# Order of the early partial output sums in the windowed GNN kernel's hand-made schedule

A Trainium2 kernel in Tile, reviewed for correctness before it was run.

## The reference

~~~python
import numpy as np
import jax
import jax.numpy as jnp
def _softmax(x, axis=-1):
    return jax.nn.softmax(x, axis=axis)
def _gelu(x):
    return jax.nn.gelu(x, approximate=True)
def _silu(x):
    return jax.nn.silu(x)
def _sigmoid(x):
    return jax.nn.sigmoid(x)
def _layernorm(x, axis=-1, eps=1e-05):
    m = jnp.mean(x, axis=axis, keepdims=True)
    v = jnp.var(x, axis=axis, keepdims=True)
    return (x - m) / jnp.sqrt(v + eps)
def _scatter_add(tgt, idx, src, axis=0):
    return tgt.at[idx].add(src)
def _segment_sum(src, seg, n):
    return jax.ops.segment_sum(src, seg, n)
kernel_name = 'mk_gnn_resnorm_d1_gnn_r8_2b60a8'
def setup_inputs(seed: int=0):
    np.random.seed(seed)
    _w = jnp.asarray
    def _rec_inputs():
        import jax
        import jax.numpy as jnp
        _gk = jax.random.key(seed)
        x = -8.776e-05 + 1 * jax.random.normal(jax.random.fold_in(_gk, 1), (1250, 512), jnp.float32)
        src = jax.random.randint(jax.random.fold_in(_gk, 2), (40000,), 0, 1250, jnp.int32)
        dst = jax.random.randint(jax.random.fold_in(_gk, 3), (40000,), 0, 1250, jnp.int32)
        _o = jnp.argsort(dst, stable=True)
        src = src[_o]
        dst = dst[_o]
        edge_attr_3 = -0.000369394 + 0.57735 * jax.random.normal(jax.random.fold_in(_gk, 11), (40000, 3), jnp.float32)
        edge_weight = jax.random.uniform(jax.random.fold_in(_gk, 13), (40000,), jnp.float32, 0.0, 1.39999)
        return (x, src, dst, edge_attr_3, edge_weight)
    x, src, dst, edge_attr_3, edge_weight = _rec_inputs()
    def _L0_gnn_setup():
        import jax, jax.numpy as jnp
        import numpy as np
        N_NODES = 1250
        N_EDGES = 20000
        R_CUT = 1.4415
        N_RBF = 20
        def silu(x):
            return x * jax.nn.sigmoid(x)
        def _painn_block(x, edge_index, edge_attr1, edge_attr2, W1, b1, W2, b2, W3, b3, U, V, Wu1, bu1, Wu2, bu2):
            src, dst = (edge_index[0], edge_index[1])
            E = src.shape[0]
            x_j = x[src]
            v_j = x_j[:, :384].reshape(E, 128, 3)
            s_j = x_j[:, 384:]
            s_j = silu(s_j @ W1 + b1) @ W3 + b3
            r = edge_attr2[:, None]
            n = jnp.arange(1, N_RBF + 1, dtype=x.dtype)
            rbf = jnp.sqrt(2.0 / R_CUT) * jnp.sin(n * jnp.pi * r / R_CUT) / r
            cutoff = 0.5 * (jnp.cos(jnp.pi * r / R_CUT) + 1.0) * (r < R_CUT)
            edge_basis = rbf * cutoff @ W2 + b2
            split = s_j * edge_basis
            s1, s2, s3 = (split[:, :128], split[:, 128:256], split[:, 256:])
            v_msg = v_j * s1[:, :, None] + s3[:, :, None] * edge_attr1[:, None, :]
            msg = jnp.concatenate([v_msg.reshape(E, 384), s2], axis=1)
            x = x + jax.ops.segment_sum(msg, dst, num_segments=N_NODES)
            x_j = x[src]
            v = x_j[:, :384].reshape(E, 3, 128)
            v = v @ U
            v_V = v @ V
            v = v.reshape(E, 128, 3)
            v_V = v_V.reshape(E, 128, 3)
            norm = jnp.linalg.norm(v_V, axis=2)
            s = x_j[:, 384:]
            h = silu(jnp.concatenate([norm, s], axis=1) @ Wu1 + bu1) @ Wu2 + bu2
            s1, s2, s3 = (h[:, :128], h[:, 128:256], h[:, 256:])
            v = v * s1[:, :, None]
            dot = jnp.einsum('ijk,ijk->ij', v, v_V)
            scal = dot + s3
            msg = jnp.concatenate([v.reshape(E, 384), scal], axis=1)
            x = x + jax.ops.segment_sum(msg, dst, num_segments=N_NODES)
            return x
        key = jax.random.key(seed)
        ks = jax.random.split(key, 12)
        x = jax.random.normal(ks[0], (N_NODES, 512), jnp.float32)
        edge_index = jax.random.randint(ks[1], (2, N_EDGES), 0, N_NODES, dtype=jnp.int64)
        ea1 = jax.random.normal(ks[2], (N_EDGES, 3), jnp.float32)
        edge_attr1 = ea1 / jnp.linalg.norm(ea1, axis=1, keepdims=True)
        edge_attr2 = jax.random.uniform(ks[3], (N_EDGES,), jnp.float32) * 1.3 + 0.1
        def lin(k, fi, fo):
            return (jax.random.normal(k, (fi, fo), jnp.float32) / np.sqrt(fi)).astype(jnp.float32)
        return {'x': x, 'edge_index': edge_index, 'edge_attr1': edge_attr1, 'edge_attr2': edge_attr2, 'W1': lin(ks[4], 128, 128), 'b1': jnp.zeros(128, jnp.float32), 'W2': lin(ks[5], 20, 384), 'b2': jnp.zeros(384, jnp.float32), 'W3': lin(ks[6], 128, 384), 'b3': jnp.zeros(384, jnp.float32), 'U': lin(ks[7], 128, 128), 'V': lin(ks[8], 128, 128), 'Wu1': lin(ks[9], 256, 128), 'bu1': jnp.zeros(128, jnp.float32), 'Wu2': lin(ks[10], 128, 384), 'bu2': jnp.zeros(384, jnp.float32)}
    _L0_gnn_all = _L0_gnn_setup()
    _L0_gnn_in = {k: v for k, v in _L0_gnn_all.items() if k in ('W1', 'b1', 'W2', 'b2', 'W3', 'b3', 'U', 'V', 'Wu1', 'bu1', 'Wu2', 'bu2')}
    del _L0_gnn_all
    return {'x': x, 'src': src, 'dst': dst, 'edge_attr_3': edge_attr_3, 'edge_weight': edge_weight, 'L0_gnn_W1': _L0_gnn_in['W1'], 'L0_gnn_b1': _L0_gnn_in['b1'], 'L0_gnn_W2': _L0_gnn_in['W2'], 'L0_gnn_b2': _L0_gnn_in['b2'], 'L0_gnn_W3': _L0_gnn_in['W3'], 'L0_gnn_b3': _L0_gnn_in['b3'], 'L0_gnn_U': _L0_gnn_in['U'], 'L0_gnn_V': _L0_gnn_in['V'], 'L0_gnn_Wu1': _L0_gnn_in['Wu1'], 'L0_gnn_bu1': _L0_gnn_in['bu1'], 'L0_gnn_Wu2': _L0_gnn_in['Wu2'], 'L0_gnn_bu2': _L0_gnn_in['bu2']}
def reference(x, src, dst, edge_attr_3, edge_weight, L0_gnn_W1, L0_gnn_b1, L0_gnn_W2, L0_gnn_b2, L0_gnn_W3, L0_gnn_b3, L0_gnn_U, L0_gnn_V, L0_gnn_Wu1, L0_gnn_bu1, L0_gnn_Wu2, L0_gnn_bu2):
    import jax
    import jax.numpy as jnp
    def _L0_gnn_ref(x, edge_index, edge_attr1, edge_attr2, W1, b1, W2, b2, W3, b3, U, V, Wu1, bu1, Wu2, bu2):
        import jax, jax.numpy as jnp
        import numpy as np
        N_NODES = 1250
        N_EDGES = 20000
        R_CUT = 1.4415
        N_RBF = 20
        def silu(x):
            return x * jax.nn.sigmoid(x)
        def _painn_block(x, edge_index, edge_attr1, edge_attr2, W1, b1, W2, b2, W3, b3, U, V, Wu1, bu1, Wu2, bu2):
            src, dst = (edge_index[0], edge_index[1])
            E = src.shape[0]
            x_j = x[src]
            v_j = x_j[:, :384].reshape(E, 128, 3)
            s_j = x_j[:, 384:]
            s_j = silu(s_j @ W1 + b1) @ W3 + b3
            r = edge_attr2[:, None]
            n = jnp.arange(1, N_RBF + 1, dtype=x.dtype)
            rbf = jnp.sqrt(2.0 / R_CUT) * jnp.sin(n * jnp.pi * r / R_CUT) / r
            cutoff = 0.5 * (jnp.cos(jnp.pi * r / R_CUT) + 1.0) * (r < R_CUT)
            edge_basis = rbf * cutoff @ W2 + b2
            split = s_j * edge_basis
            s1, s2, s3 = (split[:, :128], split[:, 128:256], split[:, 256:])
            v_msg = v_j * s1[:, :, None] + s3[:, :, None] * edge_attr1[:, None, :]
            msg = jnp.concatenate([v_msg.reshape(E, 384), s2], axis=1)
            x = x + jax.ops.segment_sum(msg, dst, num_segments=N_NODES)
            x_j = x[src]
            v = x_j[:, :384].reshape(E, 3, 128)
            v = v @ U
            v_V = v @ V
            v = v.reshape(E, 128, 3)
            v_V = v_V.reshape(E, 128, 3)
            norm = jnp.linalg.norm(v_V, axis=2)
            s = x_j[:, 384:]
            h = silu(jnp.concatenate([norm, s], axis=1) @ Wu1 + bu1) @ Wu2 + bu2
            s1, s2, s3 = (h[:, :128], h[:, 128:256], h[:, 256:])
            v = v * s1[:, :, None]
            dot = jnp.einsum('ijk,ijk->ij', v, v_V)
            scal = dot + s3
            msg = jnp.concatenate([v.reshape(E, 384), scal], axis=1)
            x = x + jax.ops.segment_sum(msg, dst, num_segments=N_NODES)
            return x
        return _painn_block(x, edge_index, edge_attr1, edge_attr2, W1, b1, W2, b2, W3, b3, U, V, Wu1, bu1, Wu2, bu2)
    edge_index = jnp.stack([src, dst])
    x = _layernorm(x + _L0_gnn_ref(x, edge_index, edge_attr_3, edge_weight, L0_gnn_W1, L0_gnn_b1, L0_gnn_W2, L0_gnn_b2, L0_gnn_W3, L0_gnn_b3, L0_gnn_U, L0_gnn_V, L0_gnn_Wu1, L0_gnn_bu1, L0_gnn_Wu2, L0_gnn_bu2), axis=-1)
    return x
_drawn_inputs = setup_inputs
def setup_inputs(seed=0):
    import zlib
    import numpy as np
    out = dict(_drawn_inputs(seed))
    spreads = {'L0_gnn_b1': (0.0, 0.1),
     'L0_gnn_b2': (0.0, 0.347),
     'L0_gnn_b3': (0.0, 0.1),
     'L0_gnn_bu1': (0.0, 2.0),
     'L0_gnn_bu2': (0.0, 2.0)}
    factors = {}
    for name, (base, spread) in spreads.items():
        noise = np.random.default_rng([zlib.crc32(name.encode()), seed]).standard_normal(out[name].shape)
        drawn = base * np.exp(spread * noise) if base else spread * noise
        out[name] = jnp.asarray(drawn.astype(out[name].dtype))
    for name, factor in factors.items():
        out[name] = (out[name] * factor).astype(out[name].dtype)
    return out
~~~

## The kernel before

This version deadlocked:

~~~text
DeadlockException: Deadlock detected!
Tile begun_3784 (needed by I-3785, InstTensorCopy from kernel.py::1168) is waiting for a slot of tag 'begun' (without tag= or offset=, a tile's tag is its name) of pool 'msg' (bufs=1); all of that tag's slots are held by begun_3716.
Tile work_3803 (needed by I-3804, InstMatmult from kernel.py::1017) is waiting for a slot of tag 'work' (without tag= or offset=, a tile's tag is its name) of pool 'ps_work' (bufs=1); all of that tag's slots are held by work_3769.
If the tiles on a line above must be live at the same time, raise bufs= for their tag or give some of them another tag.
  line 1795, in kernel: with tile.TileContext(nc) as tc:
~~~

Parts that the change does not touch are left out, as marked.

~~~python
import itertools
import math
from contextlib import ExitStack
import numpy as np
import concourse.bass as bass
import concourse.tile as tile
from concourse import mybir
from concourse._compat import with_exitstack
F32 = mybir.dt.float32
F16 = mybir.dt.float16
BF16 = mybir.dt.bfloat16
F32R = mybir.dt.float32r
I32 = mybir.dt.int32
AF = mybir.ActivationFunctionType
ALU = mybir.AluOpType
AX = mybir.AxisListType
PSUM = bass.MemoryType.PSUM
P = 128
C = 128
V = 3 * C
R_CUT = 1.4415
N_RBF = 20
EPS = 1e-05
MAGIC = 12582912.0
TWO_PI = float(np.nextafter(np.float32(2.0 * math.pi), np.float32(0.0)))
NORM = 0.5 * math.sqrt(2.0 / R_CUT)
FEAT = 32
BIAS_ROWS = 65
CARRY = 4
CHUNK = 512
TPC = CHUNK // P
CPG = 4
SHARE = 16
MARGIN = 8
WIN = SHARE + 2 * MARGIN
GSPAN = CPG * SHARE
REACH = GSPAN - SHARE + WIN
KEPT = P - 2 * MARGIN
LOW = 256
PARTS = 5
PACK = 4096.0
REC = 8
GROUP = 4
LEAD = 3
LAG = 2
# ... lines 46 to 71 left out
):
# ... lines 73 to 75 left out
    NB = -(-n_nodes // P)
    tail = n_nodes - (NB - 1) * P
    NCH = -(-n_edges // CHUNK)
    NGR = -(-NCH // CPG)
    NCP = NGR * CPG
# ... lines 81 to 86 left out
    const = ctx.enter_context(tc.tile_pool(name="const", bufs=1))
    fields = ctx.enter_context(tc.tile_pool(name="fields", bufs=1))
    sh.counts = fields.tile([P, NB, NGR * GSPAN + REACH - GSPAN], F16, name="counts")
# ... lines 90 to 94 left out
    front = front_scope.enter_context(tc.tile_pool(name="front", bufs=1))
    ps_front = front_scope.enter_context(tc.tile_pool(name="ps_front", bufs=1, space=PSUM))
# ... lines 97 to 108 left out
    def numbers(shape, pattern, base, step, name):
        t = const.tile(shape, F32, name=name)
# ... lines 111 to 115 left out
    def load(engine, ap, shape, name):
        t = const.tile(shape, F32, name=name)
        engine.dma_start(t, ap)
        return t
    ones = const.tile([P, P], F32)
    nc.vector.memset(ones, 1.0)
    warm = const.tile([P, 1], F32, name="warm")
    nc.vector.memset(warm, 0.0)
    def keep_warm(n):
        idle = ps_front.tile([P, 4 * P], F32, name="pp", bufs=4)
# ... lines 126 to 128 left out
    bias_f = front.tile([BIAS_ROWS - 1 + 32, V], F32, name="bias_f")
    nc.vector.memset(bias_f, 0.0)
    sh.nodes = const.tile([P, NB * width], F32, name="nodes")
# ... lines 132 to 137 left out
    dst_r = front.tile([NCP, CHUNK], I32, name="dst_r")
    nc.gpsimd.memset(dst_r[unfilled:, :], inside)
    diff = front.tile([P, P], I32)
# ... lines 141 to 144 left out
    sh.more = const.tile([P, 3 * size], F32, name="more")
# ... lines 146 to 170 left out
    ident = const.tile([P, P], F32)
    nc.vector.tensor_scalar(ident, diff, 0.0, None, op0=ALU.is_equal)
    sh.ones_r = const.tile([BIAS_ROWS, P], BF16, name="ones_r")
    nc.vector.tensor_copy(sh.ones_r, ones[:BIAS_ROWS, :])
    share = front.tile([NCP, 1], F32)
# ... lines 176 to 178 left out
    w2_sb = const.tile([P, V + CARRY], F32)
    nc.vector.memset(w2_sb, 0.0)
    row_i = front.tile([P, 1], I32)
    nc.vector.tensor_copy(row_i, part)
    nc.vector.tensor_scalar(row_i, row_i, -WIN, None, op0=ALU.bitwise_and)
    place = front.tile([P, 3], F32)
    nc.vector.tensor_copy(place[:, 2:3], row_i)
    own = front.tile([P, 1], F32, name="own")
# ... lines 187 to 204 left out
    sh.sel = const.tile([P, 2, P], F32, name="sel")
    for k in range(2):
        nc.gpsimd.tensor_scalar(sh.sel[:, k, :], lane, place[:, k : k + 1], None, op0=ALU.is_equal)
    sh.number = const.tile([P, 2 * P], F16, name="number")
# ... lines 209 to 212 left out
    sh.basis = const.tile([P, TPC * CPG, FEAT], F32, name="basis")
    nc.gpsimd.memset(sh.basis[:, :, N_RBF:], 0.0)
    nc.gpsimd.memset(sh.basis[:, :, N_RBF], 1.0)
    sh.node_x = const.tile([P, width], F32, name="node_x")
    nc.gpsimd.memset(sh.node_x, 0.0)
    nc.gpsimd.memset(sh.att_r[unfilled:, :], 0.0)
    sh.shifts = const.tile([P, 16], F32, name="shifts")
# ... lines 220 to 222 left out
    sh.carried = fields.tile([P, NGR, TPC * CPG, CARRY], F32, name="carried")
    sh.attr, sh.local = sh.carried[:, :, :, :3], sh.carried[:, :, :, 3]
    sh.weight = fields.tile([P, NGR, TPC * CPG], F32, name="weight")
    sh.src_i = fields.tile([P, NGR, TPC * CPG], I32, name="src_i")
    sh.src_f = fields.tile([P, NGR, TPC * CPG], F32, name="src_f")
    sh.table1 = tc.dram_tile([NB * P, V + 2 * C], F32, name="table1")
    sh.table2 = tc.dram_tile([NB * P, width], F32, name="table2")
    def by_tile(ps, t, col, per, to, bufs):
        turn_tiles(ps.tile([P, TPC, P], F32, name="tp", bufs=bufs), t, col, per, to)
# ... lines 232 to 240 left out
    sh.h_t = const.tile([C, NB * P], F32, name="h_t")
    by_block = sh.h_t.rearrange("c (b p) -> c b p", p=P)
    def turn_s(blocks):
        tp = ps_front.tile([P, 4 * P], F32, name="xs", bufs=2)
# ... lines 245 to 247 left out
        s_t = front.tile([C, 4 * P], F32, name="s_t", bufs=3)
        nc.scalar.copy(s_t[:, :n], tp[:, :n])
        return s_t[:, :n]
    def inner_layer(s_t, blocks):
        step = blocks[1] - blocks[0]
        hp = ps_front.tile([C, 4 * P], F32, name="pp", bufs=4)[:, : len(blocks) * P]
# ... lines 254 to 258 left out
    sh.bias = const.tile([BIAS_ROWS, V + 2 * C], BF16, name="bias")
# ... lines 260 to 272 left out
    def make_rows(blocks):
        for b in blocks:
            pp = ps_front.tile([P, 4 * P], F32, name="pp", bufs=4)[:, :V]
# ... lines 276 to 283 left out
    local_r = front.tile([NCP, CHUNK], F32)
    nc.gpsimd.tensor_scalar(local_r, dst_r, share, None, op0=ALU.subtract)
    nc.gpsimd.tensor_scalar(sh.src_r, sh.src_r.bitcast(I32), float(MARGIN), None, op0=ALU.add)
    ends = front.tile([NCP, 2], F32)
    misses = front.tile([NCP, 1], F32)
    missed_i = fields.tile([1, 1], I32)
    missed = ps_front.tile([1, 1], F32)
# ... lines 291 to 317 left out
    tc.add_manual_dep(
# ... lines 319 to 365 left out
def turns(nc, rbf, r, half_n, n):
    ratio = rbf.tile([P, n], F32, name="ratio")
    nc.vector.tensor_scalar(ratio, r, 1.0 / R_CUT, 1.0, op0=ALU.mult, op1=ALU.min)
    turn = rbf.tile([P, n, N_RBF + 1], F32, name="turn")
# ... lines 370 to 375 left out
    whole = rbf.tile([P, n, N_RBF + 1], F32, name="whole")
# ... lines 377 to 379 left out
def waves(nc, rbf, turn, n):
    wave = rbf.tile([P, n, N_RBF + 1], F32, name="wave")
    nc.scalar.activation(wave, turn, AF.Sin, scale=TWO_PI)
    return wave
def damp(nc, rbf, r, wave, basis, n):
    inv = rbf.tile([P, n], F32, name="inv")
    nc.vector.reciprocal(inv, r)
    nc.vector.scalar_tensor_tensor(inv, r, R_CUT, inv, op0=ALU.is_lt, op1=ALU.mult)
    cut = rbf.tile([P, n], F32, name="cut")
# ... lines 389 to 395 left out
def second_table(tc, sh):
    nc = tc.nc
    NB, width, x1, ident = sh.NB, sh.width, sh.x1, sh.ident
    with tc.tile_pool(name="upd1", bufs=1) as one, tc.tile_pool(
        name="upd2", bufs=1
    ) as two, tc.tile_pool(name="ps_upd", bufs=1, space=PSUM) as ps_upd:
        vu = one.tile([P, NB, V], F32)
        vv = one.tile([P, NB, V], F32)
# ... lines 404 to 407 left out
        for b in range(NB):
            tp = ps_upd.tile([P, 4, P], F32, name="tp", bufs=2)
            for i in range(4):
                nc.tensor.transpose(tp[:, i, :], x1[:, b, i * C : (i + 1) * C], ident)
            x_t = two.tile([P, 3, P], F32)
            nc.vector.tensor_copy(x_t, tp[:, :3, :])
            nc.scalar.copy(s_t[:, b, :], tp[:, 3, :])
            vu_p = ps_upd.tile([P, 3, C], F32)
            vut_p = ps_upd.tile([C, 3, P], F32)
# ... lines 417 to 423 left out
            vu_t = two.tile([C, 3, P], F32)
            nc.vector.tensor_copy(vu_t, vut_p)
            vv_p = ps_upd.tile([P, 3, C], F32)
# ... lines 427 to 430 left out
            square = two.tile([P, V], F32)
# ... lines 432 to 436 left out
        for b in range(NB):
            np_ = ps_upd.tile([P, P], F32, name="tp", bufs=2)
            nc.tensor.transpose(np_, length[:, b, :], ident)
            n_t = two.tile([C, P], F32)
            nc.vector.tensor_copy(n_t, np_)
            hp = ps_upd.tile([C, P], F32)
            nc.tensor.matmul(hp, sh.wu1_sb[:, 0, :], n_t, start=True, stop=False)
            nc.tensor.matmul(hp, sh.wu1_sb[:, 1, :], s_t[:, b, :], start=False, stop=True)
            h_t = two.tile([C, P], F32)
            nc.scalar.activation(h_t, hp, AF.Silu, bias=sh.bu1_sb)
            sp = ps_upd.tile([P, 2, C], F32)
# ... lines 448 to 451 left out
            s13 = two.tile([P, 2, C], F32)
            nc.vector.tensor_add(s13, sp, sh.bu2_sb)
            row = two.tile([P, width], F32)
# ... lines 455 to 459 left out
            prod = two.tile([P, V], F32)
            nc.vector.tensor_mul(prod, row[:, :V], vv[:, b, :])
            dot = two.tile([P, C], F32)
# ... lines 463 to 467 left out
def normalize(tc, sh, pool, row, y, low, high, node):
    nc = tc.nc
    stats = pool.tile([P, 6], F32, name="stats")
    nc.vector.bn_stats(stats, row)
    moments = pool.tile([P, 2], F32, name="moments")
    nc.vector.bn_aggr(moments, stats)
    scale = pool.tile([P, 1], F32, name="scale")
# ... lines 475 to 482 left out
def first_table(tc, sh):
    nc = tc.nc
    NB = sh.NB
    with tc.tile_pool(name="node1", bufs=1) as one, tc.tile_pool(
        name="node2", bufs=2
    ) as two, tc.tile_pool(name="ps_node", bufs=2, space=PSUM) as ps_node:
        s_t = one.tile([C, NB * P], F32)
        h_t = one.tile([C, NB * P], F32)
        for b0 in range(0, NB, 4):
            n = min(4, NB - b0)
            cols = slice(b0 * P, (b0 + n) * P)
            tp = ps_node.tile([P, 4 * P], F32)
# ... lines 495 to 497 left out
            hp = ps_node.tile([C, 4 * P], F32)
            nc.tensor.matmul(hp[:, : n * P], sh.w1_sb, s_t[:, cols], start=True, stop=True)
            nc.scalar.activation(h_t[:, cols], hp[:, : n * P], AF.Silu, bias=sh.b1_sb)
        for b in range(NB):
            pp = ps_node.tile([P, V], F32)
            nc.tensor.matmul(pp, sh.ones_r, sh.bias[:, :V], start=True, stop=False)
            nc.tensor.matmul(pp, h_t[:, b * P : (b + 1) * P], sh.w3_sb, start=False, stop=True)
            table_row(nc, sh, pp, b, two.tile([P, V + 2 * C], F32, name="row"))
# ... lines 506 to 513 left out
def windowed(tc, sh):
# ... lines 515 to 518 left out
    NP = NB * P
    BANK = 512
    EPG = TPC * CPG
    BLOCK_REACH = P + WIN - SHARE
    CASTS = 2
    FADES = 4
# ... lines 525 to 534 left out
    NT = len(batches)
# ... lines 536 to 553 left out
    with tc.tile_pool(
        name="msg", bufs=4
    ) as pool, tc.manual_schedule(), ExitStack() as banks:
        number = sh.number
        turn = pool.tile([P, 2, EPG, N_RBF], F32, name="turn", bufs=1)
        upper, lower = (
            pool.tile([P, NB, width], F32R, name=name, bufs=1) for name in ("upper", "lower")
        )
        NE = NGR * EPG
        every = sh.weight.rearrange("p g t -> p (g t)")
        inv = pool.tile([P, V], F32, name="vv", bufs=1)[:, :NE]
        ratio = pool.tile([P, NE], F32, name="ratio", bufs=1)
        quarter = pool.tile([P, 1], F32, name="quarter", bufs=1)
        eps = pool.tile([P, 1], F32, name="eps", bufs=1)
        rooted = pool.tile([P, 1], F32, name="rooted", bufs=1)
        fade = pool.tile([P, NE], F32, name="fade", bufs=1)
        src_f = sh.src_f.rearrange("p g t -> p (g t)")
        low = pool.tile([P, NE], F32, name="low", bufs=1)
        worth, less = every, src_f
        column = pool.tile([P, NE, 2], F16, name="column", bufs=1)
        part = pool.tile([P, V], F32, name="square", bufs=1)[:, :NE]
# ... lines 575 to 608 left out
        sums = {1: pool.tile([P, width], F32, name="sums_1", bufs=2)}
        def work():
            return ps_work.tile([P, BANK], F32, name="work")
# ... lines 612 to 616 left out
        def gather(t, behind=None):
            g, i = batches[t]
            rows_t = next(rooms)
            for j in tiles(g, i):
# ... lines 621 to 629 left out
                if behind is not None and j == 0:
                    tc.add_manual_dep(
# ... lines 632 to 677 left out
        def turn_basis(g):
# ... lines 679 to 684 left out
            turned[g] = pool.tile([P, TPC, P], F32, name="basis_t", bufs=2)
# ... lines 686 to 692 left out
        def make_hot(t):
            g, i = batches[t]
            hots[t] = pool.tile([P, CPG, WIN], F32, name="hot", bufs=2)
# ... lines 696 to 705 left out
        def make_spread(t):
            g, i = batches[t]
            spread[t] = pool.tile([P, CPG, 3, WIN], F32, name="spread", bufs=2)
# ... lines 709 to 717 left out
        def distances(t):
            g, i = batches[t]
            onehots[t] = pool.tile([P, CPG, P], F16, name="one", bufs=3)
# ... lines 721 to 735 left out
        def new_banks(name, sizes):
            factor_banks.close()
            banks.push(factor_banks)
            of = factor_banks.enter_context(tc.tile_pool(name=name, bufs=1, space=PSUM))
            return [
                of.tile([P, n, BANK], F32, name=f"{name}_{k}") for k, n in enumerate(sizes)
# ... lines 742 to 769 left out
        def make_pair(t):
            g, i = batches[t]
            pair = pool.tile([P, CPG, PARTS * WIN], F16, name="pair", bufs=2)
# ... lines 773 to 784 left out
        def add_messages(t):
            g, i = batches[t]
            b, odd = divmod(g, 2)
            if i == 0:
                aggs[g] = ps_sum.tile([P, width], F32, name="agg")
            if i == 0 and not odd:
                alongs[b] = ps_sum.tile([C, BANK], F32, name="along")[
# ... lines 792 to 832 left out
        def close_group(g):
            agg, rows = aggs.pop(g), group_rows(g)
            if g % 2 == 0:
                assert rows == P
                sums[g] = pool.tile([P, width], F32, name="sums_0", bufs=1)
# ... lines 838 to 844 left out
            if g % 2 and g + 2 < NGR:
                assert rows == P
                sums[g + 2] = pool.tile([P, width], F32, name="sums_1", bufs=2)
                nc.scalar.copy(sums[g + 2][P - WIN :, :], agg[P - WIN :, :])
        def close_along(b):
            along_of[b] = pool.tile([C, 3, P], F32, name="along_of", bufs=1)
            nc.scalar.copy(along_of[b], alongs[b][:, :, :P])
            if b + 1 < NB:
                along_passed[b + 1] = pool.tile(
# ... lines 854 to 862 left out
        def close_links(g):
            adj = links(g)
            if g + 1 < NGR:
                passed[g + 1] = pool.tile([P, PARTS, REACH - GSPAN], F32, name="passed", bufs=1)
                nc.scalar.copy(passed[g + 1], adj[:, :, GSPAN:])
            high = pool.tile([P, PARTS, GSPAN], F32, name="high", bufs=1)
# ... lines 869 to 886 left out
        def sum_block(b, k):
            if k == 0:
                blks[b] = (
                    work() if b < NB - 1 else ps_sum.tile([P, BANK], F32, name="along")
# ... lines 891 to 906 left out
        QUARTER = P // 4
# ... lines 908 to 915 left out
        def after_factors(got):
            tc.add_manual_dep(
# ... lines 918 to 924 left out
        def take_block(b):
            blk, xb = blks.pop(b), node_x
            x1 = pool.tile([P, width], F32, name="x1", bufs=3)
# ... lines 928 to 941 left out
        def turn_nodes(b):
            tp = work() if b < NB - 1 else ps_sum.tile([P, width], F32, name="agg")
# ... lines 944 to 947 left out
            x_t = pool.tile([P, 4, P], F32, name="x_t", bufs=1)
            nc.scalar.copy(x_t.rearrange("p i n -> p (i n)"), tp)
            upd[b] = [x_t]
        def times_u(b):
            x_t = upd[b][0]
            vu_p = work() if b < NB - 1 else ps_sum.tile([P, BANK], F32, name="adj")
# ... lines 954 to 957 left out
            vu = pool.tile([P, V], F32, name="vu", bufs=1)
            nc.scalar.copy(vu, vu_p[:, :V])
            upd[b].insert(1, vu)
        def times_uv(b):
            x_t = upd[b][0]
            vv_p = work() if b < NB - 1 else ps_sum.tile([P, BANK], F32, name="along")
# ... lines 964 to 967 left out
            square = pool.tile([P, V], F32, name="square", bufs=1)
            nc.scalar.activation(square, vv_p[:, :V], AF.Square)
            vv = vv_p[:, :V]
            if b < NB - 1:
                vv = pool.tile([P, V], F32, name="vv", bufs=1)
# ... lines 973 to 979 left out
        def add_parts(b):
            flat = upd[b].pop()
            total = pool.tile([P, C], F32, name="s1", bufs=1)
# ... lines 983 to 998 left out
        def root(b):
            tp = upd[b].pop()
            n_t = pool.tile([C, P], F32, name="n_t", bufs=1)
# ... lines 1002 to 1009 left out
        def curve(b):
            hp = upd[b][0]
            h_t = pool.tile([C, P], F32, name="h_t", bufs=1)
# ... lines 1013 to 1033 left out
        def keep_scale(b):
            sp = upd[b].pop()
            s1 = pool.tile([P, C], F32, name="s1", bufs=1)
# ... lines 1037 to 1052 left out
        def dot_ahead(b):
            vu, vv = upd[b][1:3]
            prod = pool.tile([P, V], F32, name="square", bufs=1)
            nc.vector.tensor_mul(prod, vu, vv)
            dot = pool.tile([P, V], F32, name="vv", bufs=1)[:, :C]
# ... lines 1058 to 1061 left out
        def dot_row(b):
# ... lines 1063 to 1068 left out
            if b < NB - 2:
                prod = pool.tile([P, V], F32, name="square", bufs=1)
# ... lines 1071 to 1098 left out
        KEPT_APART = 4
        in_factors = (1, 3, 5, 2)
        out_banks = {}
        def accumulator(b):
# ... lines 1103 to 1107 left out
            return ps_sum.tile([P, width], F32, name=name)
# ... lines 1109 to 1131 left out
        def behind_rows(made):
            if ended:
                tc.add_manual_dep(
# ... lines 1135 to 1138 left out
        def cast_counts(copy, name, bufs, size, blocks):
            to = pool.tile([P, size, P], F32R, name=name, bufs=bufs)
# ... lines 1141 to 1165 left out
        def copy_begun(b, chain=None):
            to = pool.tile([P, width], F32, name="begun", bufs=1)
            nc.scalar.copy(to, accs.pop(b))
            if b < KEPT_APART:
                store_begun(chain, to)
            else:
                rest[b] = to
        def store_begun(chain, to):
            n = row_order.index(chain)
            nc.sync.dma_start(spilled[n * P : (n + 1) * P, :], to)
        def join_rest(chain):
            to = rest.pop(chain[0])
            nc.vector.tensor_add(to, to, sh.h_t[:, :width])
            store_begun(chain, to)
        def join_kept(b):
            nc.gpsimd.tensor_add(rest[b], rest[b], sh.h_t[:, :width])
        def add_out(b, first, end):
            new = b not in accs
            if new:
                accs[b] = accumulator(b)
            products(accs[b], b, first, end, new, end == NB)
        ending = {}
        def end_out(b, by_vector):
            row = rest.pop(b)
            nc.vector.tensor_add(row, row, accs.pop(b))
            stats = pool.tile([P, 6], F32, name="stats")
            nc.vector.bn_stats(stats, row)
            moments = pool.tile([P, 2], F32, name="moments")
            nc.vector.bn_aggr(moments, stats)
            scale = pool.tile([P, 2], F32, name="scale")
            nc.scalar.activation(scale[:, 0:1], moments[:, 1:2], AF.Sqrt, bias=eps)
            if not by_vector:
                nc.scalar.activation(scale[:, 1:2], moments[:, 0:1], AF.Identity, scale=-1.0)
            ending[b] = row, scale, moments[:, 0:1]
        def norm_out(b, queues=()):
            row, scale, mean = ending.pop(b)
            nc.vector.reciprocal(scale[:, 0:1], scale[:, 0:1])
            if not queues:
                nc.scalar.activation(scale[:, 1:2], scale[:, 1:2], AF.Identity, scale=scale[:, 0:1])
                nc.scalar.activation(
                    row, row, AF.Identity, scale=scale[:, 0:1], bias=scale[:, 1:2]
                )
            ending[b] = row
            n = len(queues)
            for k, queue in enumerate(queues):
                cols = slice(k * width // n, (k + 1) * width // n)
                nc.vector.tensor_scalar(
                    row[:, cols], row[:, cols], mean, scale[:, 0:1],
                    op0=ALU.subtract, op1=ALU.mult,
                )
                store_out(b, queue, cols)
        def store_out(b, queue, cols=slice(0, width)):
            row = ending[b]
            low, high, node = places(sh, b)
            for i, j in by_sixteen(high - low):
                queue.dma_start(
                    sh.out[node + i : node + j, cols], row[low + i : low + j, cols]
                )
        last_step = {}
        for t, (g, _) in enumerate(batches):
            last_step[g] = t
        first, early, late, dve, mid, amid = {}, {}, {}, {}, {}, {}
        def at(when, step, rank, fn, *args):
            when.setdefault(step, []).append((rank, fn, args))
        for g in range(NGR):
            end = last_step[g] + 1
            at(early, end, 0, close_group, g)
            if g == NGR - 1:
                at(dve, end - 4, 9, clear_unused, g)
                at(early, end, 0.3, close_links, g)
            if end + 1 < NT:
                at(amid, end + 1, 1, low_counts, g)
            else:
                at(dve, end, 5, low_counts, g)
        for t in range(NT):
            if t + 1 < NT:
                at(first, t, 9, distances, t + 1)
                at(early, t, 5, mark_sources, t + 1)
        for g in range(1, NGR, 2):
            base, n = 4 * g - 4, min(2, NGR - g)
            if base:
                at(amid, base - 3, 4, make_turns, g, n, 0)
            else:
                at(dve, 0, 4, make_turns, g, n, 0)
            at(dve, max(0, base - 2), 5, make_turns, g, n, 1)
            at(dve, base - 1 if base else 1, 6, make_turns, g, n, 2)
            at(*((early, base + 1, 5.5) if base else (dve, 1, 7)), make_turns, g, n, 3)
            at(amid, base + 2, 5, make_basis, g)
            at(early, base + 2, 7, carry, g)
            at(first, base + 3, 1, turn_basis, g)
            if n > 1:
                at(dve, base + 3, 4, make_basis, g + 1)
                at(early, base + 4, 7, carry, g + 1)
                at(early, base + 5, 1, turn_basis, g + 1)
        begins, ends = [], {}
        for b in range(NB):
            begin = last_step[2 * b + 1] + 1
            begins.append(begin)
            if b < NB - 1:
                assert begin == 8 * b + 8
                at(late, begin, 1, sum_block, b, 0)
                at(first, begin + 1, 1, sum_block, b, 1)
                links_at = (
                    (dve, 1, 1, take_block), (dve, 2, 6, keep_rest), (early, 3, 6, turn_nodes),
                    (early, 4, 1, times_u), (late, 4, 1, times_uv), (late, 5, 1, lengths),
                    (first, 6, 3, root), (late, 6, 1, hidden), (first, 7, 1, curve),
                    (late, 7, 1, factors), (dve, 8, 1, scale_row), (dve, 9, 3, dot_row),
                )
                last = (early, 10, 6)
                if b == NB - 2:
                    links_at = (
                        (dve, 1, 1, take_block), (dve, 2, 6, keep_rest), (early, 2, 1, turn_nodes),
                        (early, 3, 1, times_u), (late, 3, 1, times_uv), (late, 4, 1, lengths),
                        (early, 5, 6, root), (early, 6, 1, hidden), (early, 6, 6, curve),
                        (first, 8, 5, factors), (first, 8, 6, keep_scale), (first, 8, 7, scale_row),
                        (first, 8, 8, dot_row), (early, 8, -1, factors_of_s),
                    )
                    last = (early, 8, -0.8)
                elif b == NB - 3:
                    last = (late, 10, 1)
            else:
                at(early, begin, 0.1, sum_block, b, 0)
                at(early, begin, 0.35, sum_block, b, 1)
                links_at = (
                    (dve, 0, 3, take_block), (dve, 2, 4, keep_rest), (early, 1, 6, turn_nodes),
                    (early, 2, 1, times_uv), (late, 2, 1, times_u), (late, 3, 1, lengths),
                    (first, 4, 3, root), (early, 4, 1, hidden), (first, 5, 1, curve),
                    (early, 5, 1, factors), (dve, 6, 1, scale_row),
                    (dve, 6, 1, dot_row),
                )
                last = (first, 7, 1)
            if b in by_vector:
                if b < NB - 1:
                    at(first, begin + 4, 0, add_parts, b)
                    at(early, begin + 8, -0.9, add_parts, b)
                else:
                    at(dve, begin + 2, 3, add_parts, b)
                    at(dve, begin + 2, 3.5, dot_ahead, b)
            if b < NB - 1:
                for k in range(4):
                    at(mid, begin - (5 if b else 3) + k, 1, fetch_part, b, k)
            else:
                at(dve, begin - 3, 9, fetch_nodes, b)
            if b < KEPT_APART:
                for k in range(4):
                    at(mid, begin + 7 + k // 2, 2, keep_part, b, k)
            for when, step, rank, fn in links_at:
                at(when, begin + step, rank, fn, b)
            when, step, rank = last
            if begin + step < NT:
                ends[b] = end = begin + step
                at(when, end, rank, end_row, b)
                parts = (first, end + 1, 2), (dve, end + 1, 6)
            else:
                ends[b] = end = begin + step
                at(when, end, rank, end_row, b)
                parts = ((dve, end - 1, 2),)
            if b == NB - 3:
                parts = parts[0], (dve, NT - 1, 5)
            if b == NB - 2:
                parts = (early, NT, 0.5), (dve, NT, 7)
            for k, (when, step, rank) in enumerate(parts):
                at(when, step, rank, part_row, b, k)
        chains = {
            (3, 0, 3): 39, (0, 0, 4): 46, (4, 0, 4): 47, (5, 0, 5): 54, (2, 0, 5): 55,
            (6, 0, 6): 62, (1, 0, 6): 63, (7, 0, 7): 70, (0, 4, 7): 71, (3, 3, 7): 76,
        }
        row_order = sorted(chains)
        assert len(row_order) == 10
        for b, _, end in sorted(chains):
            begun[b] = end
        for chain, step in chains.items():
            b, begin, end = chain
            assert step >= max(ends[end - 1] + 2, last_step[2 * b + 1] + 3) and step < NT - 3
            at(
                dve, step - 1, 9, cast_counts, nc.scalar.copy, "cast", CASTS, NB - 1,
                [(begin, end, b, 1)],
            )
            at(early, step, 4, begin_out, chain)
            at(early, step, 6.5, copy_begun, b, chain)
            if b >= KEPT_APART:
                assert 4 <= step + 1 - last_step[2 * b + 1] <= 11
                at(dve, step + 1, 1, join_rest, chain)
        last_chain = (NB - 2, 0, 5)
        begun[NB - 2] = 5
        at(
            dve, NT - 4, 9, cast_counts, nc.scalar.copy, "cast", CASTS, NB - 1,
            [(0, 5, NB - 2, 1)],
        )
        at(late, NT - 3, 9, begin_out, last_chain)
        at(first, NT - 2, 9.5, copy_begun, NB - 2)
        at(dve, NT - 2, 10, join_kept, NB - 2)
        at(early, NT, 0.6, ready_root)
        at(early, NT - 3, 7, ready_curve)
        at(dve, NT - 4, 2, load_rest)
        for step, first_row in (NT - 2, 0), (NT - 1, 5):
            at(dve, step, 8, load_begun, first_row)
        for when, step, rank, bs in ((dve, NT + 1, 10, (0, 1)), (first, ends[NB - 1], 8, (2, 3))):
            at(when, step, rank, add_begun, bs)
        old = NB - 1
        units = [
            (2, 5), (5, 5), (1, 6), (2, 6), (5, 6), (1, 7), (2, 7), (3, 7), (5, 7),
            (0, 7), (1, 8), (2, 8), (0, 8), (3, 8), (5, 8),
        ]
        ahead_of_last = (0, 1, 2, 3, 5)
        assert sorted(units) == [(b, a) for b in ahead_of_last for a in range(begun[b], old)]
        spare = (
            (early, 0, 1), (late, 0, 2), (early, 1, 2), (late, 2, 1), (late, 3, 1),
            (late, 4, 2), (early, 5, 2), (late, 5, 4),
        )
        left = iter(units)
        for when, step, n in spare:
            for b, a in itertools.islice(left, n):
                at(when, NT + step, 7, add_out, b, a, a + 1)
        assert next(left, None) is None
        copy = nc.gpsimd.tensor_copy
        at(
            dve, NT + 1, 9, cast_counts, copy, "cast_last", 1, NB + 2,
            [(old, NB, 0, NB), (begun[7], old, 7, 1)],
        )
        for when, step, rank, bs in (
            (dve, NT - 2, 9, (1, 2, 0)), (dve, NT - 2, 9, (3, 5)), (first, ends[NB - 1], 0, (6, 4)),
            (first, ends[NB - 1], 9, (old,)), (first, ends[NB - 1], 11, (old - 1,)),
        ):
            blocks = [(begun.get(b, 0), old, b, 1) for b in bs]
            by = nc.scalar.copy if bs == (6, 4) else copy
            at(when, step, rank, cast_counts, by, "cast", CASTS, NB - 1, blocks)
        def run(when, step):
            for _, fn, args in sorted(when.get(step, []), key=lambda task: task[0]):
                fn(*args)
        att_r = sh.att_r
        def turn_u():
            tp = work()
            nc.tensor.transpose(tp[:, :C], sh.u_sb, ident)
            ut = pool.tile([C, P], F32, name="n_t", bufs=1)
            nc.scalar.copy(ut, tp[:, :C])
            upd["ut"] = ut
        def make_uv():
            tp = work()
            nc.tensor.matmul(tp[:, :C], upd.pop("ut"), sh.v_sb, start=True, stop=True)
            nc.scalar.copy(uv_sb, tp[:, :C])
        at(late, 5, 1, turn_u)
        at(late, 6, 1, make_uv)
        def turn_attr(k, tp):
            sh.turn_tiles(tp, att_r, k, 3, sh.attr[:, :, :, k])
        uv_sb = pool.tile([C, C], F32, name="uv", bufs=1)
        by_low, by_half = floors(part, 3, LOW), floors(low, 4, P)
        next(by_low)
        ratios()
        cosines()
        for k in range(3):
            make_turns(0, 1, k)
        fades(slice(0, EPG))
        make_turns(0, 1, 3)
        make_basis(0)
        for _ in by_low:
            pass
        next(by_half)
        ps_work = banks.enter_context(tc.tile_pool(name="ps_work", bufs=1, space=PSUM))
        ps_sum = banks.enter_context(tc.tile_pool(name="ps_sum", bufs=1, space=PSUM))
        [eb] = new_banks("eb", [CPG])
        made_in.update({t: eb for t in range(NT - 3)})
        for k in range(3):
            to = (
                ps_sum.tile([P, BANK], F32, name=("agg", "along")[k]) if k < 2 else work()
            )
            turn_attr(k, to.rearrange("p (i e) -> p i e", i=TPC))
        carry(0)
        turn_basis(0)
        for _ in by_half:
            pass
        fades(slice(EPG, NE))
        split_sources()
        all_links = ps_sum.tile([P, BANK], F32, name="adj")
        fades_at = spare_columns(all_links)
        bring_fades(1)
        for g in range(1 + FADES, NGR, FADES):
            at(early, 4 * g - 3, 6, bring_fades, g)
        distances(0)
        mark_sources(0)
        at(dve, 6, 9, nc.vector.memset, sums[1][P - WIN :, :], 0.0)
        three = node_x.rearrange("(r q) f -> r q f", q=32)[:3, 0, :]
        for h in range(2):
            nc.sync.dma_start(
                three[:, h * C : (h + 1) * C],
                sh.bu2.rearrange("(h o c) -> h o c", o=1, c=C)[2 * h].to_broadcast([3, C]),
            )
        at(dve, 4, 9, sh.part_bias, nc.vector, node_x[:, : 2 * C], slice(V, V + 2 * C))
        at(dve, 4, 9.1, nc.vector.memset, node_x[:MARGIN, : 2 * C], 0.0)
        ahead = 3
        for t in range(ahead - 1):
            gather(t)
        gather(ahead - 1, edge_factors(0))
        behind = set(amid) - {last + 1 for last in last_step.values()}
        for t in range(max(*first, *early, *late, *dve, *mid) + 1):
            if t < NT:
                messages(t)
            if t == NT - 4:
                assert all(len(tiles(*batches[u])) == CPG // 2 for u in range(NT - 3, NT))
                made_in[NT - 3], made_in[NT - 2] = new_banks("halves", [CPG // 2] * 2)
                made_in[NT - 1] = made_in[NT - 3]
            if t == NT - 1:
                out_banks.update(zip(in_factors, new_banks("out", [1] * CPG), strict=True))
            run(first, t)
            if 1 <= t <= NT:
                add_messages(t - 1)
                if t not in behind:
                    count_links(t - 1)
            run(early, t)
            if t + 1 < NT - 2:
                made = edge_factors(t + 1)
            if t + 1 in (NT - 3, NT - 2):
                edge_factors(t + 2)
            if t + ahead < NT:
                gather(t + ahead, made if t + ahead < NT - 2 else None)
            if t in behind:
                count_links(t - 1)
            run(mid, t)
            run(late, t)
            run(dve, t)
        soon_out = 0, 1, 2
        for k, rows in enumerate((upper, lower)):
            for b in soon_out:
                nc.tensor.matmul(
                    accs[b], casts[old, b], rows[:, old, :], start=False, stop=(k == 1)
                )
        order = (0, 1, 2, 3, 5, 6, 4, 7, old, old - 1)
        first_out = {b: begun.get(b, 0) for b in (4, 6, 7, old - 1)} | {3: old, 5: old}
# ... lines 1494 to 1506 left out
def _general(ctx, tc, sh):
# ... lines 1508 to 1516 left out
    EP = max(p for p in range(1, P + 1) if n_edges % p == 0)
    EJ = n_edges // EP
    NG = n_edges // (GROUP * P) + NB
    NT = NG * GROUP
    edges = ctx.enter_context(tc.tile_pool(name="edges", bufs=1))
    sh.bu2_sb = edges.tile([P, 2, C], F32, name="bu2_sb")
# ... lines 1523 to 1533 left out
    sort_pool = sort_scope.enter_context(tc.tile_pool(name="sort", bufs=1))
    dst_i = sort_pool.tile([EP, EJ], I32)
    nc.sync.dma_start(dst_i, sh.dst.rearrange("(p j) -> p j", p=EP))
    src_e = sort_pool.tile([EP, EJ], I32)
    nc.sync.dma_start(src_e, sh.src.rearrange("(p j) -> p j", p=EP))
    attr_e = sort_pool.tile([EP, EJ, 3], F32)
# ... lines 1540 to 1543 left out
    before = edges.tile([P, P], F32)
    diff = sort_pool.tile([P, P], I32)
    nc.gpsimd.iota(diff, pattern=[[1, P]], base=0, channel_multiplier=-1)
    nc.vector.tensor_scalar(before, diff, 0.0, None, op0=ALU.is_gt)
    ones = sort_pool.tile([P, EJ], F32)
    nc.vector.memset(ones, 1.0)
    group_no = edges.tile([P, NG], F32)
# ... lines 1551 to 1558 left out
    slots = edges.tile([P, NT, REC], F32)
# ... lines 1560 to 1563 left out
    blk_i = sort_pool.tile([EP, EJ], I32)
    nc.vector.tensor_scalar(blk_i, dst_i, 7, None, op0=ALU.logical_shift_right)
    low_i = sort_pool.tile([EP, EJ], I32)
    nc.vector.tensor_scalar(low_i, dst_i, P - 1, None, op0=ALU.bitwise_and)
    rec_e = sort_pool.tile([EP, EJ, REC], F32)
# ... lines 1569 to 1575 left out
    upto = sort_pool.tile([EP, NB, EJ], F32)
# ... lines 1577 to 1581 left out
    total = sort_pool.tile([EP, NB], F32)
    nc.vector.tensor_copy(total, upto[:, :, EJ - 1])
    start = edges.tile([P, NB], F32)
    end = edges.tile([P, NB], F32)
    first = sort_pool.tile([EP, NB], F32)
    with tc.tile_pool(name="ps_sort", bufs=1, space=PSUM) as ps_sort:
        rows_before = ps_sort.tile([EP, NB], F32)
        nc.tensor.matmul(rows_before, before[:EP, :EP], total, start=True, stop=True)
        count = ps_sort.tile([P, NB], F32)
        nc.tensor.matmul(count, ones[:EP, :P], total, start=True, stop=True)
        groups_i = edges.tile([P, NB], I32)
# ... lines 1593 to 1596 left out
        groups = edges.tile([P, NB], F32)
# ... lines 1598 to 1609 left out
    slot = sort_pool.tile([EP, EJ], F32)
    nc.vector.tensor_reduce(slot, upto.rearrange("p b j -> p j b"), AX.X, ALU.add)
    slot_i = sort_pool.tile([EP, EJ], I32)
    nc.vector.tensor_copy(slot_i, slot)
    tile_i = sort_pool.tile([EP, EJ], I32)
    nc.vector.tensor_scalar(tile_i, slot_i, 7, None, op0=ALU.logical_shift_right)
    lane_i = sort_pool.tile([EP, EJ], I32)
    nc.vector.tensor_scalar(lane_i, slot_i, P - 1, None, op0=ALU.bitwise_and)
    row_i = sort_pool.tile([EP, EJ], I32)
# ... lines 1619 to 1630 left out
    keep = edges.tile([P, NG], F32)
# ... lines 1632 to 1636 left out
    last_f = edges.tile([P, NB], F32)
    nc.vector.tensor_scalar(last_f, end, -1.0, float(P), op0=ALU.add, op1=ALU.mult)
    last_i = edges.tile([P, NB], I32)
# ... lines 1640 to 1643 left out
    for st in scatters:
        tc.add_manual_dep(got.ins, st.ins.name, sync, reason="it reads all edges' records")
    src_i = edges.tile([P, NT], I32)
    nc.vector.tensor_copy(src_i, slots[:, :, 5])
    basis = edges.tile([P, NT, FEAT], F32)
    nc.gpsimd.memset(basis[:, :, N_RBF:], 0.0)
    nc.gpsimd.memset(basis[:, :, N_RBF], 1.0)
    NQ = 8
    TQ = NT // NQ
    with tc.tile_pool(name="rbf", bufs=2) as rbf:
# ... lines 1654 to 1657 left out
    def edge_sums(table, sums, begin, finish, add, pool, ps_agg):
# ... lines 1659 to 1661 left out
        def close_group(g):
            total_g = pool.tile([P, width], F32, name="total_g", bufs=4)
# ... lines 1664 to 1668 left out
        for step in range(NT + LAG):
            t = step
            if t < NT:
                rows_t = pool.tile([P, wide], F32, name="rows_t", bufs=3)
# ... lines 1673 to 1679 left out
                hots[t] = pool.tile([P, P], F32, name="hot", bufs=4)
                nc.vector.tensor_scalar(hots[t], lane, slots[:, t, 4:5], None, op0=ALU.is_equal)
            t = step - LAG
            if t >= 0:
                g, i = divmod(t, GROUP)
                if i == 0:
                    aggs[g] = ps_agg.tile([P, width], F32, name="agg")
# ... lines 1687 to 1692 left out
        for b in range(NB):
            block = pool.tile([P, width], F32, name="block", bufs=4)
# ... lines 1695 to 1701 left out
    with tc.tile_pool(name="msg", bufs=4) as pool, tc.tile_pool(
        name="ps_agg", bufs=2, space=PSUM
    ) as ps_agg, tc.tile_pool(name="ps_eb", bufs=4, space=PSUM) as ps_eb, tc.tile_pool(
        name="ps_bt", bufs=2, space=PSUM
    ) as ps_bt, tc.manual_schedule():
        basis_t, ebs, msgs = {}, {}, {}
        def turn_basis(g):
            tp = ps_bt.tile([P, P], F32, name="tp")
# ... lines 1710 to 1712 left out
            basis_t[g] = pool.tile([P, P], F32, name="basis_t")
            nc.scalar.copy(basis_t[g], tp)
        def edge_factors(t):
# ... lines 1716 to 1718 left out
            ebs[t] = ps_eb.tile([P, V], F32, name="eb")
# ... lines 1720 to 1723 left out
        def begin1(t, rows_t):
# ... lines 1725 to 1727 left out
            msg = pool.tile([P, V + 2 * C], F32, name="msg")
            nc.vector.tensor_mul(msg[:, V:], rows_t[:, V:], eb[:, C:])
            along = pool.tile([P, V], F32, name="along")
# ... lines 1731 to 1757 left out
    with tc.tile_pool(name="fin", bufs=3) as pool, tc.tile_pool(
        name="ps_fin", bufs=2, space=PSUM
    ) as ps_agg:
        nc.vector.tensor_add(xt, xt, x1)
        def add2(b, block):
            nc.vector.tensor_add(x1[:, b, :], xt[:, b, :], block)
            n = P if b < NB - 1 else sh.tail
            y = pool.tile([P, width], F32, name="y")
# ... lines 1766 to 1769 left out
_INS = [
# ... lines 1771 to 1774 left out
_OUTS = [((1250, 512), "float32")]
def kernel(**inputs):
# ... lines 1777 to 1780 left out
    for name in _INS:
        a = np.ascontiguousarray(inputs[name])
        arrays[f"in_{name}_dram"] = a
        args.append(
            nc.dram_tensor(
# ... lines 1786 to 1788 left out
    for i, (shape, dtype) in enumerate(_OUTS):
        args.append(
            nc.dram_tensor(
# ... lines 1792 to 1799 left out
~~~

## The change

While edge messages are still streaming, the kernel starts the second segment sum for finished source blocks. It accumulates a chain of products in the one `work` PSUM bank, copies it to the `begun` buffer and stores it to DRAM until the end. Chains of blocks 4 to 7 also get the block's residual (`sh.h_t`) added by `join_rest` one step later, before their store. The change swaps each later pair of neighbouring steps so that the block below `KEPT_APART`, stored at once, comes first and the block that waits for its join comes second. The single `begun` buffer then serves every chain in turn.

~~~diff
--- before.py
+++ after.py
@@ -1326,10 +1326,10 @@
                 parts = (early, NT, 0.5), (dve, NT, 7)
             for k, (when, step, rank) in enumerate(parts):
                 at(when, step, rank, part_row, b, k)
         chains = {
-            (3, 0, 3): 39, (0, 0, 4): 46, (4, 0, 4): 47, (5, 0, 5): 54, (2, 0, 5): 55,
-            (6, 0, 6): 62, (1, 0, 6): 63, (7, 0, 7): 70, (0, 4, 7): 71, (3, 3, 7): 76,
+            (3, 0, 3): 39, (0, 0, 4): 46, (4, 0, 4): 47, (2, 0, 5): 54, (5, 0, 5): 55,
+            (1, 0, 6): 62, (6, 0, 6): 63, (0, 4, 7): 70, (7, 0, 7): 71, (3, 3, 7): 76,
         }
         row_order = sorted(chains)
         assert len(row_order) == 10
         for b, _, end in sorted(chains):
~~~

## The check

The check is the build for the chip, then a run in the instruction-level simulator with its race detector on. The run must end, and the outputs must be finite and agree with the reference within bounds. The ways it can end:

A. it passes
B. a data race: two accesses to the same memory (SBUF, PSUM or DRAM) that nothing orders, a PSUM bank conflict among them
C. a semaphore race: a wait that different increments can meet, or an increment or clear that is not ordered with a wait and can change what the wait sees
D. deadlock or hang: instructions wait on each other for ever, whether the build finds the cycle, the simulator stops, or the run times out
E. NaN or inf turns up in an output or on the way
F. wrong values: finite, but they differ from the reference by more than the check allows
G. a read of memory that was never written or still holds another tile's data, or an access out of bounds
H. the build refuses the kernel: no space, an operand or instruction that the hardware rules do not allow, or a check of the builder such as low-precision accumulation
I. the chip stops the program with an error

## The review, before the run

The least trusted place is the `begun` tag, `bufs=1`, which the old order blocked.

**Slot arithmetic.** 40000 edges give 79 chunks, so `NGR` = 20 and `NB` = 10. The last group's second to fourth batches have two tiles each, as asserted, so `NT` = 80. `last_step[g]` = 4g+3, and a block begins at 8b+8.

`copy_begun` runs in `early` at rank 6.5. For b < 4 it calls `store_begun` at once. For b ≥ 4 the tile lives until `join_rest` in `dve` of step+1.
- Old: block 5 copied at 54 and joined in `dve` 55, but block 2's copy came in `early` 55. That matches the report. Blocks 6/1 and 7/0 had the same shape.
- New: 39 (b3, stored), 46 (b0, stored), 47 (b4, joined 48), 54 (b2, stored), 55 (b5, joined 56), 62 (b1, stored), 63 (b6, joined 64), 70 (b0, stored), 71 (b7, joined 72), 76 (b3, stored), 78 (b8).

Every copy now follows, in program order, the last access to the previous tile. Block 8 keeps its tile to the end, and no later call takes `begun`. The 46/47 pair has the new pattern and lies before the old report's point.

**The `work` bank.** The old second line, the matmul at 1017 (apparently `factors`), looks like a consequence: the stuck copy kept the chain's accumulator alive. New steps keep the same places modulo 8. At 55, 63 and 71, `curve` in `first` drains `work`, the chain uses it in `early`, and `factors` takes it in `late`. At 76 the chain lies between `times_uv` (late 75, drained by scalar copies) and `lengths` (late 76). The last chain takes it in late 77 and drains in first 78, before `hidden` in early 78.

**Build assertions.** `ends` for blocks 2 to 6 is 34, 42, 50, 58, 66.
- Lower bounds from `ends[end - 1] + 2` are 36, 44, 44, 52, 52, 60, 60, 68, 68, 68. Steps 39, 46, 47, 54, 55, 62, 63, 70, 71, 76 meet them, and the `last_step` bound holds too. All are below 77.
- `step + 1 - last_step[2 * b + 1]` is 9 for each of blocks 4 to 7, inside 4..11.

**Residual in `sh.h_t`.** `keep_rest(b)` is scheduled at 8b+10 and the next block's at 8b+18. The joins at 48, 56, 64 and 72 fall between 42/50, 50/58, 58/66 and 66/74. Each adds its own block's residual, assuming the hidden body fills `sh.h_t`.

**Producers.** `part_row` for block 4 finishes at step 51, for block 5 at 59, for block 6 at 67. The chains reading them start at 54, 62 and 70.

**Casts.** `CASTS` = 2. Each chain's cast is made in `dve` step-1 and consumed in `early` step. Two adjacent chains fit.

**Spill rows.** `row_order = sorted(chains)` depends on keys alone, so no row moves. Rows 0 to 4 are stored by step 70 and loaded from 78. Rows 5 to 9 are stored by 76 and loaded at 79. `begun[b]` is also unchanged, so `units` still has its 15 entries and cast sizes stay 9, 6, 8 and 12.

**PSUM space.** Four factor banks, one `work` and three `ps_sum` banks make eight. The replacement pools at 76 and 79 are untouched.

**Numerics.** The matmuls of each chain and their start/stop flags do not change, only when chains run. No shape or dtype changes.

**What stays open.** The bodies of `accumulator`, `begin_out`, `load_begun`, `add_begun` and `keep_rest` are not shown. The old build also stopped before the tail, the race detector and the comparison. A second slot cycle late in the schedule or a fault in the residual bookkeeping is the remaining risk. Nothing visible points to one.

Chances: A 0.70, B 0.05, C 0.01, D 0.10, E 0.01, F 0.06, G 0.03, H 0.03, I 0.01.

Forecast: A.

## The result

The version passed the check. It also gave the right result on a Trainium2 chip.

## Why

**The one `begun` slot.** The change moves six chains by one step each, and the version before it deadlocked on this tag. That pair of runs decides the main point.

`copy_begun` takes `pool.tile([P, width], F32, name="begun", bufs=1)` in `early` at rank 6.5. For `b < KEPT_APART` the store is issued at once, so the slot then depends only on that copy and its DMA. For the chains of blocks 4 to 7 the tile stays in `rest[b]` until `join_rest`, in `dve` of the next step.

In the old order the first clash by count is at steps 54 and 55:
- The holder comes first: block 5's tile, copied in `early` 54.
- The waiter is block 2's copy, in `early` 55.
- Block 5's `factors` call, in `late` 55, follows. Block 5 begins at step 48 and `factors` comes 7 steps later. Line 1017 of the report lies in left-out code just after the start of `curve`, so that it belongs to `factors` is an inference.
- Only then, in `dve` 55, comes the `join_rest` that would let the holder go.

So the copy waited for the holder's slot. The accumulator it should have drained stayed live, and a later matmul waited for `work`. This agrees with both lines of the report, whose tile numbers rise in the same order. Steps 62/63 and 70/71 had the same shape.

In the new order the stored block precedes the joined block in every pair: 46 then 47, 54 then 55, 62 then 63, 70 then 71. The joins fall at 48, 56, 64 and 72. The next copies after them are at 54, 62, 70 and 76. Block 8 copies at `first` 78 and nothing takes `begun` afterwards. By the same count, swapping a single pair back would restore the old clash; that was not run.

**The residual in `sh.h_t`.** Every join adds `sh.h_t[:, :width]`, whichever block it serves, so its time matters. `keep_rest` for block b is at `dve` 8b+10, rank 6, and for the next middle block at 8b+18, rank 6.

The assertion `assert 4 <= step + 1 - last_step[2 * b + 1] <= 11` confines the join to 8b+11 through 8b+18. At the upper end its rank 1 still precedes rank 6. The new joins are all at 8b+16. Without the assertion, moving a join past that window would have picked up another block's residual, if `keep_rest` is what fills the buffer. That body is left out and such a move was not run.

**Inputs of a chain.** `step >= max(ends[end - 1] + 2, last_step[2 * b + 1] + 3)` keeps a chain behind the rows it multiplies. The chains ending at 5, 6 and 7 need at least 52, 60 and 68. The steps moved earlier, to 54, 62 and 70, still meet that.

**Spill rows and sums.** `row_order = sorted(chains)` uses only the keys, so no row of `spilled` changes place. `begun[b]` is filled from the same sorted keys, so `units` still matches its assertion. A chain's block range is part of its key, so only its time changes.

**Casts.** `cast_counts` is booked at `step - 1` for the same chain, so each cast moves with its consumer and at most two adjacent chains overlap, against `CASTS = 2`.

**Not settled.** The engines have separate queues, so program order alone does not show why the join's store could not run before ScalarE's blocked copy. Something ahead of the join, or the rule of `tc.manual_schedule()`, must have closed the cycle. The report also names no step, so 55 is the first clash by count, not a reading from the report.

## On a chip

The passing simulator run leaves open how DMAs interleave on hardware: the Trainium skill, "DMA: Bandwidth & Descriptors", says that a shared queue does not order two DMAs and that only the full completion semaphore does. The chip run reported here gave the right result, but does not show it for every timing.

## The review in hindsight

The forecast was right. The deciding step was the "Slot arithmetic": listing every copy with its release and finding "Every copy now follows, in program order, the last access to the previous tile". Reading the `work` line of the report as a consequence of the blocked copy also fits the code order, with the copy in `early` 55 and `factors` in `late` 55.

Two links were left unstated. The review computed 9 for the assertion on `step + 1 - last_step[2 * b + 1]` and separately placed each join between two `keep_rest` calls, which was right. It did not say that the limits 4 and 11 are that same interval. What `keep_rest` writes stays open either way, because its body is left out.

The review also passed from program order straight to deadlock, without asking what kept the join's store from going first. The conclusion held because the new order needs no such reordering.

## What to carry to other kernels

When a hand-made schedule shares a one-slot tag, list for each tile its first write and the last access that releases it, and check that the next first write comes after that release in code order. If users hold the slot for different lengths of time, try the short holder ahead of the long one when they are neighbours, and check the write that follows the long one as well. When steps are moved, recompute each assertion on the step numbers and ask which buffer's lifetime its limits protect. A second waiter in a deadlock report may only be downstream of the first, so look for the held tile whose release comes after its waiter in the code.
